# A change to a kernel

A Trainium2 kernel in Tile. Each change is traced through the code before it is run; then its result is given, and at the end why.

## The inputs

From the reference program:

~~~python
kernel_name = 'mk_macaron_d2_jaxref_r8_cc1d8a'
~~~

The reference program's inputs, by name, type and shape:

~~~text
L0_attn_in_features: float32 [8, 512, 128]
L0_attn_W_q: float32 [128, 128]
L0_attn_W_k: float32 [128, 128]
L0_attn_W_v: float32 [128, 128]
L0_attn_W_o: float32 [128, 128]
L0_ffn_router_w: float32 [128, 8]
L0_ffn_router_b: float32 [8]
L0_ffn_W1: float32 [8, 128, 512]
L0_ffn_b1: float32 [8, 512]
L0_ffn_W2: float32 [8, 512, 128]
L0_ffn_b2: float32 [8, 128]
L1_attn_rms_mix_w: float32 [128]
L1_attn_rms_ffn_w: float32 [128]
L1_attn_Wg: float32 [128, 128]
L1_attn_bg: float32 [128]
L1_attn_Wv: float32 [128, 128]
L1_attn_bv: float32 [128]
L1_attn_Wd: float32 [128, 128]
L1_attn_bd: float32 [128]
L1_attn_W_gate: float32 [384, 128]
L1_attn_W_up: float32 [384, 128]
L1_attn_W_out: float32 [128, 384]
L1_ffn_weight: float32 [128, 128]
L1_ffn_bias: float32 [128]
~~~

## The kernel

This version passes the check below. Parts that the changes do not touch are left out, as marked.

~~~python
# ... lines 1 to 4 stand in the diff
from concourse.bass import ts
from concourse._compat import with_exitstack
F32 = mybir.dt.float32
BF16 = mybir.dt.bfloat16
I32 = mybir.dt.int32
AF = mybir.ActivationFunctionType
ALU = mybir.AluOpType
AX = mybir.AxisListType
PSUM = bass.MemoryType.PSUM
P = 128
S = 512
NT = S // P
NE = 8
NFC = 4
NH, DK = 16, 8
NR = 4
# ... lines 21 to 33 stand in the diff
C_TILE = C_TRI + P
C_RESET = {}
C_MASK = C_TILE + NTX * NE
for n in SIZES:
    C_RESET[n] = C_MASK
    C_MASK += NE * n * NT
C_HEAD = C_MASK + NR
C_ALL = C_HEAD + 2 * NR
V_MIX, V_FFN, V_BG, V_BV, V_BD = range(5)
def weave(*streams):
    live = [[g, n, 0] for g, n in streams]
    while live:
        s = min(live, key=lambda v: v[2] / v[1])
        try:
            next(s[0])
            s[2] += 1
        except StopIteration:
            live.remove(s)
@with_exitstack
def kernel_body(
# ... lines 54 to 67 left out
    consts_bf: bass.AP,
    out: bass.AP,
):
    nc = tc.nc
    nb = x.shape[1] // S
    assert nb == 8
    scale = 1.0 / float(DK) ** 0.5
    cpool = ctx.enter_context(tc.tile_pool(name="const", bufs=1))
    xpool = ctx.enter_context(tc.tile_pool(name="xs", bufs=1))
    wk = ctx.enter_context(tc.tile_pool(name="wk", bufs=2))
# ... lines 78 to 84 stand in the diff
        xt = xpool.tile([P, NT, P], F32, tag=f"x{b}", name=f"x{b}")
        X.append(xt)
    def load_x(b):
        nc.sync.dma_start(
            out=X[b], in_=x[:, ts(b, S)].rearrange("p (t d) -> p t d", t=NT)
        )
    def const(name, ap, dtype=F32, eng=None):
# ... lines 92 to 151 stand in the diff
        tp = psum_row(f"tp_{name}")
        for t in range(NT):
            nc.tensor.transpose(tp[:, ts(t, P)], src[:, t, :], ident)
        return tp
    def power(v, eps, name):
        rs = small.tile([P, NT], F32, tag="rs", name=f"rs_{name}")
        nc.vector.tensor_scalar_add(rs, v, eps)
        nc.gpsimd.tensor_tensor(rs, rs, mhalf, ALU.pow)
        return rs
    def moments(src, name):
        st = small.tile([P, NT, nc.vector.BN_STATS_DIM], F32, tag="bst", name=f"st_{name}")
        mv = small.tile([P, NT, nc.vector.BN_AGGR_DIM], F32, tag="bmv", name=f"mv_{name}")
        for t in range(NT):
            nc.vector.bn_stats(out=st[:, t, :], in_=src[:, t, :])
        for t in range(NT):
            nc.vector.bn_aggr(out=mv[:, t, :], in_=st[:, t, :])
        return mv
    def normed(src, mv, rs, name, tag="u", bufs=2):
        u = wk.tile([P, NT, P], F32, tag=tag, name=f"{tag}_{name}", bufs=bufs)
        for t in range(NT):
            nc.vector.tensor_scalar(
                u[:, t, :], src[:, t, :], mv[:, t, 0:1], rs[:, t : t + 1],
                ALU.subtract, ALU.mult,
            )
        return u
    def layernorm(b, name, **kw):
# ... lines 178 to 183 stand in the diff
        if scale is None:
            nc.scalar.copy(ut, tp)
        else:
            nc.scalar.activation(ut, tp, AF.Copy, scale=scale)
        return ut
    def bcast(t, n):
        return t.unsqueeze(2).to_broadcast([P, t.shape[1], n])
    def first_of_max(l, name):
        GT = l.shape[1]
        rank = expert_rank[:, 0:GT, :]
        m = rt.tile([P, GT], F32, tag="rt_m", name=f"m_{name}")
        nc.vector.tensor_reduce(m, l, AX.X, ALU.max)
        k = rt.tile([P, GT, NE], F32, tag="rt_k", name=f"k_{name}", bufs=1)
# ... lines 197 to 203 left out
    def data_from(ins, others):
        for o in others:
            tc.add_manual_dep(
                ins.ins, o.ins.name,
                mybir.DependencyInfo(mybir.DependencyClass.Sync, mybir.DependencyReason.DATA),
                reason="rows",
            )
    def unordered(ins, key):
        tc.declare_no_dep(ins.ins, group=key, reason="rows of their own")
# ... lines 213 to 218 stand in the diff
        GT, NTL = len(bs) * NT, tiles_of(len(bs))
        restart = cst[:, C_RESET[len(bs)] : C_RESET[len(bs)] + NE * GT]
# ... lines 221 to 227 stand in the diff
            lp = psum_row(f"lp_{s}_{b}")
            for t in range(NT):
                nc.tensor.matmul(lp[:, ts(t, NE)], ut[:, ts(t, P)], rw_s, start=True, stop=True)
            nc.vector.tensor_tensor(
                lg[:, ts(n, NT), :], lp[:, 0 : NT * NE].rearrange("p (t e) -> p t e", e=NE),
                rb_s.unsqueeze(1).to_broadcast([P, NT, NE]), ALU.add,
            )
            us.append(u)
            yield
# ... lines 237 to 247 left out
        nc.tensor.matmul(in_tile, before, by_expert, start=True, stop=True)
# ... lines 249 to 258 left out
        big = 1.5 * 2.0**23
# ... lines 260 to 265 left out
        base = rt.tile([P, NE], F32, tag="rt_ba", name=f"base_{name}")
# ... lines 267 to 275 left out
        at = rt.tile([P, 2, GT], I32, tag="rt_at", name=f"at_{name}", bufs=2)
# ... lines 277 to 290 left out
        g1 = rt.tile([P, 2, GT], F32, tag="rt_g1", name=f"g1_{name}", bufs=2)
# ... lines 292 to 297 left out
        for n in range(len(bs)):
            for k in range(2):
                for t in range(NT):
                    i = n * NT + t
                    ins = nc.gpsimd.indirect_dma_start(
# ... lines 303 to 305 left out
                        bounds_check=NTL * TW - 1, oob_is_err=False,
                    )
                    scattered.append(unordered(ins, f"out{name}"))
                yield
        groups[s, g] = dict(at=at, gates=g1, eid=eid, scattered=scattered, stored=[])
    def moe_tiles(s, g):
        NTL = tiles_of(len(GROUPS[s][g]))
        state = groups[s, g]
        T = {}
# ... lines 315 to 321 stand in the diff
            xs = wk.tile([P, 2, P], F32, tag="xs", name=f"xs_{name}", bufs=4)
            ins = nc.sync.dma_start(
                out=xs, in_=rows_in[g][ts(i, TW), :].rearrange("(h p) c -> p h c", p=P)
            )
            data_from(ins, state["scattered"])
            T[i] = dict(wx=wx, xs=xs, name=name)
        def rows_turned(i):
            t = T[i]
            xp = psum_row(f"xp_{t['name']}")
            for h in range(2):
                nc.tensor.transpose(xp[:, ts(h, P)], t["xs"][:, h, :], ident)
            t["xt"] = wk.tile([P, TW], F32, tag="xt", name=f"xt_{t['name']}", bufs=3)
            nc.vector.tensor_copy(t["xt"], xp[:, 0:TW])
# ... lines 335 to 376 stand in the diff
        for i in range(3):
# ... lines 378 to 394 stand in the diff
        at, gates = state["at"], state["gates"]
        NTL = tiles_of(len(GROUPS[s][g]))
        for n, b in enumerate(GROUPS[s][g]):
            ys = []
            for k in range(2):
                y = wk.tile([P, NT, P], F32, tag=f"y{k}", name=f"y{k}_{s}_{b}")
                for t in range(NT):
                    i = n * NT + t
                    ins = nc.gpsimd.indirect_dma_start(
                        out=y[:, t, :], out_offset=None,
                        in_=rows_out[g][0 : NTL * TW, :],
                        in_offset=bass.IndirectOffsetOnAxis(ap=at[:, k, i : i + 1], axis=0),
                        bounds_check=NTL * TW - 1, oob_is_err=False,
                    )
                    data_from(ins, state["stored"])
                ys.append(y)
                yield
            for k in range(2):
                for t in range(NT):
                    i = n * NT + t
                    nc.vector.scalar_tensor_tensor(
# ... lines 416 to 438 stand in the diff
            k = roped(b, ut, wk_t, wks_t, "k")
            yield
            q = roped(b, ut, wq_t, wqs_t, "q")
            yield
            vp = psum_row(f"vp_{b}")
            for t in range(NT):
                nc.tensor.matmul(
                    vp[:, ts(t, P)], ut[:, ts(t, P)], wv_t, start=True, stop=True
# ... lines 447 to 453 stand in the diff
            b, r = units[n]
            qm = wk.tile([P, S], F32, tag="qm", name=f"qm_{b}_{r}", bufs=3)
            nc.scalar.activation(qm, Q[b]["q"], AF.Copy, scale=cst[:, C_MASK + r : C_MASK + r + 1])
            ka = wk.tile([P, S], F32, tag="ka", name=f"ka_{b}_{r}", bufs=3)
            c = C_HEAD + 2 * r
            nc.gpsimd.tensor_scalar(
# ... lines 460 to 490 stand in the diff
            st = turned(nstat[r], f"st_{b}_{r}")
# ... lines 492 to 529 stand in the diff
            hd5 = Q[b]["hd"].rearrange("p t (j r d) -> p t j r d", j=4, r=NR)
            nc.vector.tensor_tensor(
                hd5[:, :, :, r, :], av4[:, :, :, 0:DK],
                rd.to_broadcast([P, NT, 4, DK]), ALU.mult,
# ... lines 534 to 541 stand in the diff
                    y[:, ts(t, P)], ht[:, ts(t, P)], wo_t, start=True, stop=True
                )
# ... lines 544 to 601 stand in the diff
        sc = small.tile([P, 16], F32, tag="q_sc", name=f"sc_{name}")[:, 0:g]
        nc.vector.tensor_scalar(sc, am, 1.0 / 7.5, 1e-30, ALU.mult, ALU.max)
        rs = small.tile([P, 16], F32, tag="q_rs", name=f"rs_{name}")[:, 0:g]
        nc.vector.reciprocal(rs, sc)
        nsc = small.tile([P, 16], F32, tag="q_ns", name=f"nsc_{name}")[:, 0:g]
        nc.vector.tensor_scalar_mul(nsc, sc, -1.0)
        def work(k, dtype=F32):
            t = wk.tile([P, 16, FB], dtype, tag=f"a{k}", name=f"q{k}_{name}")
            return t[:, 0:g, :]
        def along(t):
            return t.unsqueeze(2).to_broadcast([P, g, FB])
        y = work(0)
        nc.gpsimd.tensor_tensor(y, src, along(rs), ALU.mult)
        iz, iv = work(1, I32), work(2, I32)
        nc.vector.tensor_scalar(
            iz, y.bitcast(I32), 0x7F800000, 0x7F800000, ALU.bitwise_xor, ALU.bitwise_and
# ... lines 618 to 632 stand in the diff
        wd = quantized(wq8_s.rearrange("p (g k) -> p g k", k=FB), P // FB, "w")
        wdp = psum_row("wdp")
        nc.tensor.transpose(wdp[:, 0:P], wd.rearrange("p g k -> p (g k)"), ident)
# ... lines 636 to 642 stand in the diff
        yield
# ... lines 644 to 649 stand in the diff
        xb = X[b].rearrange("p t d -> p (t d)")
        nc.vector.scalar_tensor_tensor(xb, yp, 0.5, xb, ALU.mult, ALU.add)
        yield
    def vec(i):
        return vec_s[:, i : i + 1]
# ... lines 655 to 717 stand in the diff
        yield from mix(b)
        yield from fp6(b, 5)
        nc.sync.dma_start(
# ... lines 721 to 732 stand in the diff
                except StopIteration:
# ... lines 734 to 758 stand in the diff
    pos = np.minimum(np.arange(S), 255).astype(np.float32)
    theta = np.float32(10000.0) ** (-2.0 * np.arange(DK // 2, dtype=np.float32) / np.float32(DK))
    ang = pos[None, :] * theta.astype(np.float32)[:, None]
    p = np.arange(P)
    pair = (p % DK) // 2
    c = np.zeros((P, C_ALL), np.float32)
    sign = np.where(p % 2 == 0, -1, 1)[:, None]
    rope = np.concatenate([np.cos(ang)[pair], np.sin(ang)[pair] * sign], axis=1)
# ... lines 767 to 769 left out
    for n, at in C_RESET.items():
# ... lines 771 to 781 left out
def kernel(**inputs):
    import numpy as np
    import concourse.bacc as bacc
    from concourse.bass_utils import run_bass_kernel_spmd
    a = {k: np.asarray(v) for k, v in inputs.items()}
    x = a["L0_attn_in_features"]
    nb = x.shape[0]
    swap = np.arange(P) ^ 1
    wq, wk, wv, wo = (a[f"L0_attn_W_{n}"] for n in "qkvo")
    c, rope, cbf = _constants()
    vecs = ["L1_attn_rms_mix_w", "L1_attn_rms_ffn_w", "L1_attn_bg", "L1_attn_bv", "L1_attn_bd"]
# ... lines 793 to 801 stand in the diff
        "rw": a["L0_ffn_router_w"],
        "rb": a["L0_ffn_router_b"],
        "wattn": np.concatenate([wq.T, wq[swap].T, wk.T, wk[swap].T, wv.T, wo.T], axis=1),
        "wmix": np.concatenate([a[n].T for n in mix], axis=1),
        "wout": a["L1_attn_W_out"].T.reshape(NGF, P, P).transpose(1, 0, 2),
        "vecs": np.stack([a[n] for n in vecs], axis=1),
        "bq": a["L1_ffn_bias"],
        "wq8": a["L1_ffn_weight"],
        "consts": c,
        "rope": rope,
# ... lines 812 to 815 left out
    for name, v in given.items():
# ... lines 817 to 819 left out
        args.append(nc.dram_tensor(f"in_{name}", v.shape, dt, kind="ExternalInput").ap())
    args.append(nc.dram_tensor("out_x", (P, nb * S), F32, kind="ExternalOutput").ap())
# ... lines 822 to 826 left out
~~~

## The check

Each version is built for the chip and then run in the instruction-level simulator with its race detector on. The run must end, and the outputs must be finite and agree with the reference within bounds. A version can fail by a data race, a semaphore race, a deadlock, NaN or inf, wrong values, a read of memory that it has not written, or a refusal by the build. The simulator fills memory that was never written with NaN and refuses most reads of bytes that still belong to an earlier tile. Tile gives a tile its slot at its first write; tiles of one tag take their slots in the order in which the code first writes them, while other ready work may be reordered; a deadlock over slots is found when the kernel is built.

## Change 1, to the kernel above

~~~diff
--- before.py
+++ after.py
@@ -1,4 +1,5 @@
 from contextlib import ExitStack
+from itertools import islice
 import concourse.bass as bass
 import concourse.tile as tile
 from concourse import mybir
@@ -21,13 +22,15 @@
 FB = 32
 NGF = 3
 TW = 256
-GROUPS = {0: [[0, 1], [2, 3, 4, 5, 6, 7]], 2: [[0, 1, 2, 3], [4, 5, 6, 7]]}
+GROUPS = {0: [[0, 1, 2], [3, 4, 5, 6, 7]], 2: [[0, 1, 2, 3, 4], [5, 6, 7]]}
 SIZES = sorted({len(g) for gs in GROUPS.values() for g in gs})
 GTX = SIZES[-1] * NT
 def tiles_of(n):
     return 2 * n * S // TW + NE - 1
 NTX = tiles_of(SIZES[-1])
-E_W1, E_W2, E_B1, E_B2, E_ALL = 0, NFC * P, 2 * NFC * P, 2 * NFC * P + NFC, 2 * NFC * P + 8
+E_W1, E_W2, E_B2, E_B1 = 0, NFC * P, 2 * NFC * P, 2 * NFC * P + P
+E_ALL = E_B1 + NFC
+NWIDE = 10
 C_ID = 0
 C_WT = C_ID + P
 C_TRI = C_WT + GTX * NE
@@ -78,7 +81,7 @@
     small = ctx.enter_context(tc.tile_pool(name="small", bufs=4))
     rt = ctx.enter_context(tc.tile_pool(name="rt", bufs=2))
     dram = ctx.enter_context(tc.tile_pool(name="dram", bufs=1, space=bass.MemoryType.DRAM))
-    p_big = ctx.enter_context(tc.tile_pool(name="p_big", bufs=3, space=PSUM))
+    p_ps = ctx.enter_context(tc.tile_pool(name="p_ps", bufs=6, space=PSUM))
     p_sm = ctx.enter_context(tc.tile_pool(name="p_sm", bufs=2, space=PSUM))
     X = []
     for b in range(nb):
@@ -92,60 +95,79 @@
         t = cpool.tile(list(ap.shape), dtype, tag=name, name=name)
         (eng or nc.sync).dma_start(out=t, in_=ap)
         return t
+    ctx.enter_context(tc.manual_schedule())
     load_x(0)
     cst = const("cst", consts)
     load_x(1)
     rw_s = const("rw_s", rw)
     rb_s = cpool.tile([P, NE], F32, tag="rb_s", name="rb_s")
     nc.sync.dma_start(out=rb_s, in_=rb.partition_broadcast(P))
+    load_x(2)
     ident = cst[:, C_ID : C_ID + P]
     expert_rank = cst[:, C_WT : C_WT + GTX * NE].rearrange("p (t e) -> p t e", e=NE)
     before = cst[:, C_TRI : C_TRI + P]
     tile_no = cst[:, C_TILE : C_TILE + NTX * NE].rearrange("p (i e) -> p i e", e=NE)
     mhalf = cpool.tile([P, NT], F32, tag="mhalf", name="mhalf")
     nc.gpsimd.memset(mhalf, -0.5)
+    zero = cpool.tile([P, P], F32, tag="zero", name="zero")
+    nc.gpsimd.memset(zero, 0.0)
     ones = cpool.tile([P, P], F32, tag="ones", name="ones")
     nc.gpsimd.memset(ones, 1.0)
-    zero = cpool.tile([P, P], F32, tag="zero", name="zero")
-    nc.gpsimd.memset(zero, 0.0)
     rows_in, rows_out = [], []
     for g in range(2):
         n = max(tiles_of(len(gs[g])) for gs in GROUPS.values()) * TW
-        t = dram.tile([n, P], F32, tag=f"rows_in{g}", name=f"rows_in{g}")
+        rows_in.append(dram.tile([n, P], F32, tag=f"rows_in{g}", name=f"rows_in{g}"))
+        rows_out.append(dram.tile([n, P], F32, tag=f"rows_out{g}", name=f"rows_out{g}"))
+    def clear_rows(g):
+        n = rows_in[g].shape[0]
         nc.sync.dma_start(
-            out=t.rearrange("(n p) c -> p n c", p=P),
+            out=rows_in[g].rearrange("(n p) c -> p n c", p=P),
             in_=zero.unsqueeze(1).to_broadcast([P, n // P, P]),
         )
-        rows_in.append(t)
-        t = dram.tile([n, P], F32, tag=f"rows_out{g}", name=f"rows_out{g}")
-        rows_out.append(t)
-        if g == 0:
-            for b in range(2, nb):
-                load_x(b)
+    clear_rows(0)
+    for b in range(3, nb):
+        load_x(b)
+    def const_tile(name, ap, dtype=F32):
+        return cpool.tile(list(ap.shape), dtype, tag=name, name=name)
+    rest_of_consts = {}
+    for name, ap, dtype in (
+        ("rope", rope, F32), ("wattn", wattn, F32), ("cbf", consts_bf, BF16),
+        ("vec", vecs, F32), ("wq8", wq8, F32), ("wmix", wmix, F32), ("wout", wout, F32),
+    ):
+        rest_of_consts[name] = (const_tile(f"{name}_s", ap, dtype), ap)
+    rope_s, wattn_s, cbf, vec_s, wq8_s, wmix_s, wout_s = (t for t, _ in rest_of_consts.values())
+    half_bq = cpool.tile([P, P], F32, tag="half_bq", name="half_bq")
+    half_vec = cpool.tile([P, 2], F32, tag="half_vec", name="half_vec")
+    def load_rest():
+        clear_rows(1)
+        for t, ap in rest_of_consts.values():
+            nc.sync.dma_start(out=t, in_=ap)
+        nc.sync.dma_start(out=half_bq, in_=bq.partition_broadcast(P))
     nstat, vpad = [], []
+    for r in range(NR):
+        nstat.append(cpool.tile([P, NT, P], F32, tag=f"nstat{r}", name=f"nstat{r}"))
+    for k in range(2):
+        vpad.append(cpool.tile([P, NT * NH, 32], F32, tag=f"vpad{k}", name=f"vpad{k}"))
     def clear_for_attention():
-        for r in range(NR):
-            t = cpool.tile([P, NT, P], F32, tag=f"nstat{r}", name=f"nstat{r}")
-            tc.keep_in_program_order(nc.gpsimd.memset(t, 0.0))
-            nstat.append(t)
-        for k in range(2):
-            t = cpool.tile([P, NT * NH, 32], F32, tag=f"vpad{k}", name=f"vpad{k}")
-            tc.keep_in_program_order(nc.gpsimd.memset(t, 0.0))
-            tc.keep_in_program_order(nc.gpsimd.memset(t[:, :, DK : DK + 1], 1.0))
-            vpad.append(t)
-    rope_s = const("rope_s", rope)
-    cbf = const("cbf", consts_bf, BF16)
-    wattn_s = const("wattn_s", wattn)
-    vec_s = const("vec_s", vecs)
-    wq8_s = const("wq8_s", wq8)
-    wmix_s = const("wmix_s", wmix)
-    wout_s = const("wout_s", wout)
-    half_bq = cpool.tile([P, P], F32, tag="half_bq", name="half_bq")
-    nc.sync.dma_start(out=half_bq, in_=bq.partition_broadcast(P))
-    nc.gpsimd.tensor_scalar_mul(half_bq, half_bq, 0.5)
+        for t in nstat:
+            nc.gpsimd.memset(t, 0.0)
+            yield
+        for t in vpad:
+            nc.gpsimd.memset(t, 0.0)
+            yield
+            nc.gpsimd.memset(t[:, :, DK : DK + 1], 1.0)
+            yield
+        nc.gpsimd.tensor_scalar_mul(half_bq, half_bq, 0.5)
+        nc.gpsimd.tensor_scalar_mul(half_vec[:, 0:1], vec_s[:, V_BG : V_BG + 1], 0.5)
+        nc.gpsimd.tensor_scalar_mul(half_vec[:, 1:2], vec_s[:, V_BD : V_BD + 1], 0.5)
+        yield
     cos, sin = rope_s[:, 0:S], rope_s[:, S : 2 * S]
     ident_bf, neg_nm = cbf[:, 0:P], cbf[:, P : 2 * P]
     wq_t, wqs_t, wk_t, wks_t, wv_t, wo_t = (wattn_s[:, ts(i, P)] for i in range(6))
+    def bank(name):
+        return p_ps.tile([P, S], F32, tag="ps", name=name)
+    def wide(name, dtype=F32):
+        return wk.tile([P, E_ALL], dtype, tag="wide", name=name, bufs=NWIDE)
     def psum_row(name):
         return p_sm.tile([P, S], F32, tag="sm", name=name)
     def turned(src, name):
@@ -178,6 +200,16 @@
         mv = moments(X[b], name)
         rs = power(mv[:, :, 1], 1e-5, name)
         return normed(X[b], mv, rs, name, **kw)
+    def normed_act(src, mv, rs, name, tag="u"):
+        nb_ = small.tile([P, NT], F32, tag="nbias", name=f"nb_{tag}_{name}")
+        nc.vector.scalar_tensor_tensor(nb_, mv[:, :, 0], -1.0, rs, ALU.mult, ALU.mult)
+        u = wk.tile([P, NT, P], F32, tag=tag, name=f"{tag}_{name}", bufs=5 if tag == "um" else 4)
+        for t in range(NT):
+            nc.scalar.activation(
+                u[:, t, :], src[:, t, :], AF.Identity,
+                scale=rs[:, t : t + 1], bias=nb_[:, t : t + 1],
+            )
+        return u
     def by_feature(src, name, scale=None):
         tp = turned(src, name)
         ut = wk.tile([P, S], F32, tag="uT", name=f"uT_{name}")
@@ -213,6 +245,7 @@
         tc.add_to_no_dep_group(key, ins.ins)
         return ins
     groups = {}
+    done = set()
     def moe_front(s, g):
         name = f"{s}_{g}"
         bs = GROUPS[s][g]
@@ -221,7 +254,12 @@
         lg = rt.tile([P, GT, NE], F32, tag="rt_l", name=f"lg_{name}")
         us = []
         for n, b in enumerate(bs):
-            u = layernorm(b, f"{s}_{b}", tag="um", bufs=6)
+            while s > 0 and (s - 1, b) not in done:
+                yield
+            mv = moments(X[b], f"{s}_{b}")
+            rs = power(mv[:, :, 1], 1e-5, f"{s}_{b}")
+            yield
+            u = normed_act(X[b], mv, rs, f"{s}_{b}", tag="um")
             yield
             ut = by_feature(u, f"{s}_{b}")
             yield
@@ -315,7 +353,7 @@
         def load(i):
             name = f"{s}_{g}_{i}"
             e = nc.sync.value_load(state["eid"][0:1, i : i + 1], min_val=0, max_val=NE - 1)
-            wx = wk.tile([P, E_ALL], F32, tag="wx", name=f"wx_{name}", bufs=5)
+            wx = wide(f"wx_{name}")
             nc.sync.dma_start(
                 out=wx, in_=wexp[bass.ds(e, 1), :, :].rearrange("o p c -> p (o c)")
             )
@@ -335,42 +373,40 @@
         def first(i):
             t = T[i]
             wx = t["wx"]
-            hp = p_big.tile([P, NFC, TW], F32, tag="big", name=f"hp_{t['name']}")
-            hs = wk.tile([P, NFC, TW], F32, tag="hs", name=f"hs_{t['name']}", bufs=2)
-            for fc in range(NFC):
-                nc.tensor.matmul(
-                    hp[:, fc, :], wx[:, E_W1 + fc * P : E_W1 + (fc + 1) * P], t["xt"],
-                    start=True, stop=True,
-                )
-            for fc in range(NFC):
-                bias = wx[:, E_B1 + fc : E_B1 + fc + 1]
-                if fc % 2 == 0:
-                    nc.scalar.activation(hs[:, fc, :], hp[:, fc, :], AF.Relu, bias=bias)
-                else:
-                    nc.vector.tensor_scalar(
-                        hs[:, fc, :], hp[:, fc, :], bias, 0.0, ALU.add, ALU.max
+            hs = wide(f"hs_{t['name']}")[:, 0 : NFC * TW].rearrange("p (f n) -> p f n", f=NFC)
+            for half in range(2):
+                hp = bank(f"hp{half}_{t['name']}").rearrange("p (f n) -> p f n", f=2)
+                for k in range(2):
+                    fc = 2 * half + k
+                    nc.tensor.matmul(
+                        hp[:, k, :], wx[:, E_W1 + fc * P : E_W1 + (fc + 1) * P], t["xt"],
+                        start=True, stop=True,
                     )
+                for k in range(2):
+                    fc = 2 * half + k
+                    bias = wx[:, E_B1 + fc : E_B1 + fc + 1]
+                    if fc < 3:
+                        nc.scalar.activation(hs[:, fc, :], hp[:, k, :], AF.Relu, bias=bias)
+                    else:
+                        nc.vector.tensor_scalar(
+                            hs[:, fc, :], hp[:, k, :], bias, 0.0, ALU.add, ALU.max
+                        )
             t["hs"] = hs
         def second(i):
-            t = T[i]
+            t = T.pop(i)
             wx = t["wx"]
-            yp = p_big.tile([P, NFC, TW], F32, tag="big", name=f"yp_{t['name']}")
-            for fc in range(NFC):
-                nc.tensor.matmul(
-                    yp[:, 0, :], wx[:, E_W2 + fc * P : E_W2 + (fc + 1) * P],
-                    t["hs"][:, fc, :], start=(fc == 0), stop=(fc == NFC - 1),
-                )
-            t["yb"] = wk.tile([P, TW], F32, tag="yb", name=f"yb_{t['name']}", bufs=3)
-            nc.scalar.activation(
-                t["yb"], yp[:, 0, :], AF.Identity, bias=wx[:, E_B2 : E_B2 + 1]
-            )
-        def back(i):
-            t = T.pop(i)
-            yt = psum_row(f"yt_{t['name']}")
+            yp = bank(f"yp_{t['name']}")[:, 0:TW].rearrange("p (h d) -> p h d", h=2)
             for h in range(2):
-                nc.tensor.transpose(yt[:, ts(h, P)], t["yb"][:, ts(h, P)], ident)
+                for fc in range(NFC):
+                    nc.tensor.matmul(
+                        yp[:, h, :], t["hs"][:, fc, ts(h, P)],
+                        wx[:, E_W2 + fc * P : E_W2 + (fc + 1) * P],
+                        start=(fc == 0), stop=(fc == NFC - 1),
+                    )
             yo = wk.tile([P, 2, P], F32, tag="yo", name=f"yo_{t['name']}", bufs=3)
-            nc.vector.tensor_copy(yo, yt[:, 0:TW].rearrange("p (h d) -> p h d", h=2))
+            nc.vector.tensor_tensor(
+                yo, yp, wx[:, E_B2:E_B1].unsqueeze(1).to_broadcast([P, 2, P]), ALU.add
+            )
             state["stored"].append(nc.sync.dma_start(
                 out=rows_out[g][ts(i, TW), :].rearrange("(h p) c -> p h c", p=P), in_=yo
             ))
@@ -378,17 +414,15 @@
             load(i)
         rows_turned(0)
         yield
-        for i in range(NTL + 2):
+        for i in range(NTL + 1):
+            if i < NTL:
+                first(i)
+            if i + 1 < NTL:
+                rows_turned(i + 1)
+            if i >= 1:
+                second(i - 1)
             if i + 3 < NTL:
                 load(i + 3)
-            if i < NTL:
-                first(i)
-            if 0 <= i - 2:
-                back(i - 2)
-            if i + 1 < NTL:
-                rows_turned(i + 1)
-            if 0 <= i - 1 < NTL:
-                second(i - 1)
             yield
     def moe_combine(s, g):
         state = groups.pop((s, g))
@@ -416,23 +450,30 @@
                         X[b][:, t, :], ys[k][:, t, :], gates[:, k, i : i + 1], X[b][:, t, :],
                         ALU.mult, ALU.add,
                     )
+            done.add((s, b))
             yield
     def attention(bs, s):
         units = [(b, r) for b in bs for r in range(NR)]
+        N = len(units)
+        PIECES_A = [[(3, 0)], [(2, 0), (0, 3 * P)], [(1, 0)]]
+        PIECES_C = [[(0, 0)], [(1, 0), (3, 3 * P)], [(2, 0)]]
         Q = {}
         U = {}
         def roped(b, ut, w_a, w_b, n):
-            pa = p_big.tile([P, 2, S], F32, tag="big", name=f"pp_{n}_{b}")
-            nc.tensor.matmul(pa[:, 0, :], w_a, ut, start=True, stop=True)
-            nc.tensor.matmul(pa[:, 1, :], w_b, ut, start=True, stop=True)
-            ta = wk.tile([P, S], F32, tag=f"a{4 if n == 'q' else 5}", name=f"ta_{n}_{b}")
-            nc.vector.tensor_tensor(ta, pa[:, 0, :], cos, ALU.mult)
-            tb = wk.tile([P, S], F32, tag="a0", name=f"tb_{n}_{b}")
-            nc.vector.tensor_tensor(tb, pa[:, 1, :], sin, ALU.mult)
+            pa, pb = bank(f"pa_{n}_{b}"), bank(f"pb_{n}_{b}")
+            nc.tensor.matmul(pa, w_a, ut, start=True, stop=True)
+            nc.tensor.matmul(pb, w_b, ut, start=True, stop=True)
+            ta = wk.tile([P, S], F32, tag=f"a{0 if n == 'q' else 1}", name=f"ta_{n}_{b}")
+            nc.vector.tensor_tensor(ta, pa, cos, ALU.mult)
+            tb = wk.tile([P, S], F32, tag="a2", name=f"tb_{n}_{b}")
+            nc.vector.tensor_tensor(tb, pb, sin, ALU.mult)
             nc.gpsimd.tensor_tensor(ta, ta, tb, ALU.add)
             return ta
         def pre(b):
-            u = layernorm(b, f"{s}_{b}")
+            mv = moments(X[b], f"{s}_{b}")
+            rs = power(mv[:, :, 1], 1e-5, f"{s}_{b}")
+            yield
+            u = normed_act(X[b], mv, rs, f"{s}_{b}", tag="um")
             yield
             ut = by_feature(u, f"{s}_{b}")
             yield
@@ -447,7 +488,7 @@
                 )
             v = vpad[b % 2]
             nc.scalar.copy(v[:, :, 0:DK], vp.rearrange("p (a d) -> p a d", d=DK))
-            hd = wk.tile([P, NT, P], F32, tag="a2", name=f"hd_{b}")
+            hd = wk.tile([P, NT, P], F32, tag="a3", name=f"hd_{b}")
             Q[b] = dict(q=q, k=k, v=v, hd=hd)
             yield
         def masked(n):
@@ -460,31 +501,26 @@
                 ka, Q[b]["k"], cst[:, c : c + 1], cst[:, c + 1 : c + 2], ALU.mult, ALU.add
             )
             U[n] = dict(qm=qm, ka=ka, pms={})
-        def heads(name, stat, mov, m, lo, hi, stop):
-            pair = []
-            for jp in range(2):
-                sc = p_big.tile([P, 2, S], F32, tag="big", name=f"{name}_{jp}")
-                for k in range(2):
-                    rows = slice(32 * (2 * jp + k), 32 * (2 * jp + k) + 32)
-                    nc.tensor.matmul(
-                        sc[:, k, 0 : hi - lo], stat[rows, ts(m, P)], mov[rows, lo:hi],
-                        start=True, stop=stop,
-                    )
-                pair.append(sc)
-            return pair
-        def maxima(n, i):
+        def scores(sc, h, stat, mov, m, lo, hi, at, stop):
+            rows = slice(32 * h, 32 * h + 32)
+            nc.tensor.matmul(
+                sc[:, at : at + hi - lo], stat[rows, ts(m, P)], mov[rows, lo:hi],
+                start=True, stop=stop,
+            )
+        def maxima(n, p, h):
             b, r = units[n]
-            w = (i + 1) * P
-            pair = heads(f"sa_{b}_{r}_{i}", U[n]["qm"], Q[b]["k"], i, 0, w, False)
-            for sc in pair:
-                for k in range(2):
-                    nc.tensor.matmul(
-                        sc[:, k, w - P : w], ident_bf, neg_nm, start=False, stop=True
-                    )
-            for jp, sc in enumerate(pair):
-                at = 64 * jp + DK * ((r + 1) % NR)
+            sc = bank(f"sa_{b}_{r}_{p}_{h}")
+            c = 32 * h + DK * ((r + 1) % NR)
+            for i, at in PIECES_A[p]:
+                w = (i + 1) * P
+                scores(sc, h, U[n]["qm"], Q[b]["k"], i, 0, w, at, False)
+                nc.tensor.matmul(
+                    sc[:, at + w - P : at + w], ident_bf, neg_nm, start=False, stop=True
+                )
+            for i, at in PIECES_A[p]:
                 nc.vector.tensor_reduce(
-                    nstat[r][:, i, at : at + 33 : 32], sc[:, :, 0:w], AX.X, ALU.max, negate=True
+                    nstat[r][:, i, c : c + 1], sc[:, at : at + (i + 1) * P],
+                    AX.X, ALU.max, negate=True,
                 )
         def shifted(n):
             b, r = units[n]
@@ -492,38 +528,44 @@
             qa = wk.tile([P, S], F32, tag="qa", name=f"qa_{b}_{r}", bufs=3)
             nc.vector.tensor_tensor(qa, U[n]["qm"], st, ALU.add)
             U[n]["qa"] = qa
-        def weights(n, m):
+        def weights(n, p, h):
             b, r = units[n]
-            w = S - m * P
-            pair = heads(f"sb_{b}_{r}_{m}", U[n]["ka"], U[n]["qa"], m, m * P, S, True)
-            pms = []
-            for jp, sc in enumerate(pair):
-                pm = wk.tile([P, 2, S], F32, tag="pm", name=f"pm_{b}_{r}_{m}_{jp}", bufs=5)
-                nc.scalar.activation(pm[:, :, 0:w], sc[:, :, 0:w], AF.Exp, scale=scale)
-                nc.gpsimd.affine_select(
-                    out=pm[:, :, 0:P], in_=pm[:, :, 0:P], pattern=[[0, 2], [1, P]],
-                    compare_op=ALU.is_ge, fill=0.0, base=0, channel_multiplier=-1,
+            sc = bank(f"sb_{b}_{r}_{p}_{h}")
+            for m, at in PIECES_C[p]:
+                scores(sc, h, U[n]["ka"], U[n]["qa"], m, m * P, S, at, True)
+            pms = U[n]["pms"]
+            if (p, h // 2) not in pms:
+                pms[p, h // 2] = wide(f"pm_{b}_{r}_{p}_{h // 2}")[:, 0 : 2 * S].rearrange(
+                    "p (k n) -> p k n", k=2
                 )
-                pms.append(pm)
-            U[n]["pms"][m] = pms
-        def values(n, m):
+            pm = pms[p, h // 2]
+            w = S if p < 2 else 2 * P
+            nc.scalar.activation(pm[:, h % 2, 0:w], sc[:, 0:w], AF.Exp, scale=scale)
+            if h % 2 == 1:
+                for _, at in PIECES_C[p]:
+                    dg = pm[:, :, at : at + P]
+                    nc.gpsimd.affine_select(
+                        out=dg, in_=dg, pattern=[[0, 2], [1, P]],
+                        compare_op=ALU.is_ge, fill=0.0, base=0, channel_multiplier=-1,
+                    )
+        def values(n):
             b, r = units[n]
-            if m == 0:
-                U[n]["av"] = psum_row(f"av_{b}_{r}")
-            av, pms = U[n]["av"], U[n]["pms"].pop(m)
-            w = S - m * P
-            for j in range(4):
-                nc.tensor.matmul(
-                    av[32 * j : 32 * j + 32, m * P :],
-                    Q[b]["v"][:, m * NH + NR * j + r, :],
-                    pms[j // 2][:, j % 2, 0:w],
-                    start=(m == 0), stop=(m == NT - 1),
-                )
+            av = psum_row(f"av_{b}_{r}")
+            for p in range(3):
+                for m, at in PIECES_C[p]:
+                    for j in range(4):
+                        nc.tensor.matmul(
+                            av[32 * j : 32 * j + 32, m * P :],
+                            Q[b]["v"][:, m * NH + NR * j + r, :],
+                            U[n]["pms"][p, j // 2][:, j % 2, at : at + S - m * P],
+                            start=(m == 0), stop=(m == 2),
+                        )
+            avs = wk.tile([P, NT, P], F32, tag="a4", name=f"avs_{b}_{r}")
+            nc.scalar.copy(avs.rearrange("p t d -> p (t d)"), av)
+            U[n]["avs"] = avs
         def divided(n):
             b, r = units[n]
-            avs = wk.tile([P, NT, P], F32, tag="a1", name=f"avs_{b}_{r}")
-            nc.scalar.copy(avs.rearrange("p t d -> p (t d)"), U[n]["av"])
-            avt = turned(avs, f"avt_{b}_{r}")
+            avt = turned(U[n]["avs"], f"avt_{b}_{r}")
             av4 = avt.rearrange("p (t j d) -> p t j d", t=NT, j=4)
             rd = small.tile([P, NT, 4, 1], F32, tag="rd", name=f"rd_{b}_{r}")
             nc.vector.reciprocal(rd, av4[:, :, :, DK : DK + 1])
@@ -534,8 +576,9 @@
             )
             del U[n]
         def post(b):
-            ht = wk.tile([P, S], F32, tag="a3", name=f"ht_{b}")
+            ht = wk.tile([P, S], F32, tag="uT", name=f"ht_{b}")
             nc.scalar.copy(ht, turned(Q[b]["hd"], f"hd_{b}"))
+            yield
             y = psum_row(f"y_{b}")
             for t in range(NT):
                 nc.tensor.matmul(
@@ -544,58 +587,39 @@
             xb = X[b].rearrange("p t d -> p (t d)")
             nc.vector.tensor_tensor(xb, xb, y, ALU.add)
             del Q[b]
-        yield from pre(bs[0])
+            done.add((1, b))
+            yield
+        for _ in pre(bs[0]):
+            yield
         masked(0)
-        for i in range(NT):
-            maxima(0, i)
-            yield
-        shifted(0)
-        masked(1)
-        maxima(1, 0)
-        maxima(1, 1)
-        yield
-        N = len(units)
-        nxt = None
-        for n in range(N):
-            b, r = units[n]
-            if r == 0 and bs.index(b) + 1 < len(bs):
-                nxt = pre(bs[bs.index(b) + 1])
-            def ahead():
-                if nxt is not None:
-                    next(nxt, None)
-            weights(n, 0)
-            if n + 1 < N:
-                maxima(n + 1, 2)
-            if n > 0:
-                values(n - 1, NT - 1)
-                divided(n - 1)
-                if r == 0:
-                    post(units[n - 1][0])
-            ahead()
-            yield
-            weights(n, 1)
-            if n + 1 < N:
-                maxima(n + 1, 3)
-            values(n, 0)
-            yield
-            weights(n, 2)
-            if n + 1 < N:
-                shifted(n + 1)
-            if n + 2 < N:
-                masked(n + 2)
-                maxima(n + 2, 0)
-            values(n, 1)
-            ahead()
-            yield
-            weights(n, 3)
-            if n + 2 < N:
-                maxima(n + 2, 1)
-            values(n, 2)
-            yield
-        values(N - 1, NT - 1)
-        divided(N - 1)
-        post(bs[-1])
-        yield
+        side = []
+        for t in range(-4, 3 * N + 6):
+            if t >= 0 and t % 12 == 0 and t // 12 + 1 < len(bs):
+                side.append(pre(bs[t // 12 + 1]))
+            if (t + 6) % 3 == 0 and 0 < (t + 6) // 3 < N:
+                masked((t + 6) // 3)
+            a, c = t + 4, t
+            for h in range(4):
+                if a < 3 * N:
+                    maxima(a // 3, a % 3, h)
+                if 0 <= c < 3 * N:
+                    weights(c // 3, c % 3, (h + 2) % 4)
+                if h == 1:
+                    if (t + 1) % 3 == 0 and 0 <= (t + 1) // 3 < N:
+                        shifted((t + 1) // 3)
+                    if t >= 4 and (t - 4) % 3 == 0 and (t - 4) // 3 < N:
+                        divided((t - 4) // 3)
+            if t >= 3 and t % 3 == 0 and (t - 3) // 3 < N:
+                values((t - 3) // 3)
+            if t >= 14 and (t - 2) % 12 == 0:
+                side.append(post(bs[(t - 2) // 12 - 1]))
+            for g in list(side):
+                if next(g, side) is side:
+                    side.remove(g)
+            yield
+        for g in side:
+            for _ in g:
+                yield
     def quantized(src, g, name):
         am = small.tile([P, 16], F32, tag="q_am", name=f"am_{name}")[:, 0:g]
         nc.vector.tensor_reduce(am, src, AX.X, ALU.max, apply_absolute_value=True)
@@ -618,15 +642,15 @@
         )
         nc.vector.tensor_scalar(iz, iz, 0x40000000, 0x01000000, ALU.min, ALU.add)
         nc.vector.tensor_scalar(iv, iz, -1.0, 0x7F000000, ALU.mult, ALU.add)
-        z = work(3)
-        nc.vector.tensor_tensor(z, y, iz.bitcast(F32), ALU.mult)
-        r, d = work(4), work(5)
+        z = iz.bitcast(F32)
+        nc.vector.tensor_tensor(z, y, z, ALU.mult)
+        r = work(3)
         big = 1.5 * 2.0**23
         nc.vector.tensor_scalar(r, z, big, big, ALU.add, ALU.subtract)
-        nc.gpsimd.tensor_tensor(d, r, z, ALU.subtract)
-        nc.vector.scalar_tensor_tensor(r, d, 0.5, r, ALU.is_ge, ALU.subtract)
-        nc.vector.tensor_tensor(z, r, iv.bitcast(F32), ALU.mult)
-        nc.gpsimd.tensor_tensor(y, z, along(nsc), ALU.mult)
+        nc.gpsimd.tensor_tensor(z, r, z, ALU.subtract)
+        nc.vector.scalar_tensor_tensor(r, z, 0.5, r, ALU.is_ge, ALU.subtract)
+        nc.vector.tensor_tensor(r, r, iv.bitcast(F32), ALU.mult)
+        nc.gpsimd.tensor_tensor(y, r, along(nsc), ALU.mult)
         return y
     wd_t = cpool.tile([P, P], F32, tag="wd_t", name="wd_t")
     def fp6_weight():
@@ -636,7 +660,10 @@
         nc.scalar.copy(wd_t, wdp[:, 0:P])
     def fp6(b, s):
         name = f"{s}_{b}"
-        u = layernorm(b, name)
+        mv = moments(X[b], name)
+        rs = power(mv[:, :, 1], 1e-5, name)
+        yield
+        u = normed_act(X[b], mv, rs, name, tag="um")
         nc.gpsimd.tensor_tensor(
             X[b], X[b], half_bq.unsqueeze(1).to_broadcast([P, NT, P]), ALU.add
         )
@@ -644,6 +671,7 @@
         xd = quantized(u.rearrange("p t (g k) -> p (t g) k", k=FB), S // FB, name)
         yield
         xt = by_feature(xd.rearrange("p (t g) k -> p t (g k)", t=NT), f"xd_{name}")
+        yield
         yp = psum_row(f"yp_{name}")
         for t in range(NT):
             nc.tensor.matmul(yp[:, ts(t, P)], xt[:, ts(t, P)], wd_t, start=True, stop=True)
@@ -655,63 +683,68 @@
     def mix(b):
         mv = moments(X[b], f"m_{b}")
         rs = power(mv[:, :, 1], 1e-5, f"m_{b}")
-        u = normed(X[b], mv, rs, f"m_{b}")
+        yield
+        u = normed_act(X[b], mv, rs, f"m_{b}", tag="um")
         r2 = small.tile([P, NT], F32, tag="r2", name=f"r2_{b}")
         nc.vector.tensor_tensor(r2, rs, rs, ALU.mult)
         nc.vector.tensor_tensor(r2, r2, mv[:, :, 1], ALU.mult)
         rr = power(r2, 1e-6, f"ma_{b}")
         nc.vector.tensor_tensor(rr, rr, rs, ALU.mult)
-        xn = normed(X[b], mv, rr, f"m_{b}", tag="xn")
+        yield
+        xn = normed_act(X[b], mv, rr, f"m_{b}", tag="xn")
         yield
         xnt = by_feature(xn, f"xn_{b}", scale=vec(V_MIX))
         yield
-        def gate(i, func, bias, n):
+        def gate(i, bias, half, n):
             pg = psum_row(f"pg{n}_{b}")
             nc.tensor.matmul(pg, wmix_s[:, ts(i, P)], xnt, start=True, stop=True)
-            t = wk.tile([P, S], F32, tag=f"a{i}", name=f"gt{n}_{b}")
-            nc.scalar.activation(t, pg, func, bias=vec(bias))
+            t = wk.tile([P, S], F32, tag=("qm", "ka", "qa")[i], name=f"gt{n}_{b}", bufs=3)
+            nc.scalar.activation(t, pg, AF.Tanh, bias=bias, scale=half)
             return t
-        d = gate(2, AF.Sigmoid, V_BD, "d")
-        g = gate(0, AF.Sigmoid, V_BG, "g")
-        vv = gate(1, AF.Tanh, V_BV, "v")
-        nc.vector.tensor_scalar(d, d, 0.998, 0.001, ALU.mult, ALU.add)
-        nc.gpsimd.tensor_tensor(g, g, vv, ALU.mult)
-        h = wk.tile([P, NT, P], F32, tag="a3", name=f"scan_{b}")
+        d = gate(2, half_vec[:, 1:2], 0.5, "d")
+        g = gate(0, half_vec[:, 0:1], 0.5, "g")
+        yield
+        vv = gate(1, vec(V_BV), 1.0, "v")
+        nc.vector.tensor_scalar(d, d, 0.499, 0.5, ALU.mult, ALU.add)
+        nc.vector.scalar_tensor_tensor(g, g, 1.0, vv, ALU.add, ALU.mult)
+        h = wk.tile([P, NT, P], F32, tag="ka", name=f"scan_{b}", bufs=3)
         nc.vector.tensor_tensor_scan(
             h.rearrange("p t d -> p (t d)"), d, g, 0.0, ALU.mult, ALU.add
         )
         yield
         uf = u.rearrange("p t d -> p (t d)")
-        nc.vector.tensor_tensor(uf, uf, turned(h, f"h_{b}"), ALU.add)
+        nc.vector.scalar_tensor_tensor(uf, turned(h, f"h_{b}"), 0.5, uf, ALU.mult, ALU.add)
         nc.gpsimd.tensor_tensor(X[b], X[b], u, ALU.add)
         mv = moments(u, f"f_{b}")
         r2 = small.tile([P, NT], F32, tag="r2", name=f"r2f_{b}")
         nc.vector.tensor_tensor(r2, mv[:, :, 0], mv[:, :, 0], ALU.mult)
         nc.vector.tensor_tensor(r2, r2, mv[:, :, 1], ALU.add)
         rr = power(r2, 1e-6, f"mb_{b}")
-        xf = wk.tile([P, NT, P], F32, tag="xn", name=f"xf_{b}")
+        yield
+        xf = wk.tile([P, NT, P], F32, tag="xn", name=f"xf_{b}", bufs=4)
         nc.vector.tensor_tensor(xf, u, bcast(rr, P), ALU.mult)
         yield
         xft = by_feature(xf, f"xf_{b}", scale=vec(V_FFN))
         yield
         sgs = []
         for f in range(NGF):
-            pg = p_big.tile([P, 2, S], F32, tag="big", name=f"gu_{b}_{f}")
-            nc.tensor.matmul(pg[:, 0, :], wmix_s[:, ts(3 + f, P)], xft, start=True, stop=True)
-            nc.tensor.matmul(pg[:, 1, :], wmix_s[:, ts(6 + f, P)], xft, start=True, stop=True)
-            sg = wk.tile([P, S], F32, tag=f"a{f}", name=f"silu_{b}_{f}")
-            nc.scalar.activation(sg, pg[:, 0, :], AF.Silu)
-            nc.vector.tensor_tensor(sg, sg, pg[:, 1, :], ALU.mult)
+            pg, pu = bank(f"gt_{b}_{f}"), bank(f"up_{b}_{f}")
+            nc.tensor.matmul(pg, wmix_s[:, ts(3 + f, P)], xft, start=True, stop=True)
+            nc.tensor.matmul(pu, wmix_s[:, ts(6 + f, P)], xft, start=True, stop=True)
+            sg = wk.tile([P, S], F32, tag=("qm", "ka", "qa")[f], name=f"silu_{b}_{f}", bufs=3)
+            nc.scalar.activation(sg, pg, AF.Silu)
+            nc.vector.tensor_tensor(sg, sg, pu, ALU.mult)
             sgs.append(sg)
             yield
         yo = psum_row(f"yo_{b}")
-        for f in range(NGF):
-            nc.tensor.matmul(yo, wout_s[:, f, :], sgs[f], start=(f == 0), stop=(f == NGF - 1))
-        ys = wk.tile([P, NT, P], F32, tag="a4", name=f"ys_{b}")
-        nc.scalar.copy(ys.rearrange("p t d -> p (t d)"), yo)
-        yield
+        for t in range(NT):
+            for f in range(NGF):
+                nc.tensor.matmul(
+                    yo[:, ts(t, P)], sgs[f][:, ts(t, P)], wout_s[:, f, :],
+                    start=(f == 0), stop=(f == NGF - 1),
+                )
         xb = X[b].rearrange("p t d -> p (t d)")
-        nc.vector.tensor_tensor(xb, xb, turned(ys, f"ys_{b}"), ALU.add)
+        nc.vector.tensor_tensor(xb, xb, yo, ALU.add)
         yield
     def tail(b):
         yield from fp6(b, 3)
@@ -721,12 +754,13 @@
             out=out[:, ts(b, S)].rearrange("p (t d) -> p t d", t=NT), in_=X[b]
         )
     def tails(bs):
-        pend = [tail(b) for b in bs]
+        pend = list(bs)
         live = []
-        step = 0
+        step = 6
         while pend or live:
-            if pend and len(live) < 2 and step % 8 == 0:
-                live.append(pend.pop(0))
+            if pend and len(live) < 4 and step >= 6 and (2, pend[0]) in done:
+                live.append(tail(pend.pop(0)))
+                step = 0
             for g in list(live):
                 try:
                     next(g)
@@ -734,25 +768,32 @@
                     live.remove(g)
             step += 1
             yield
+    def then(*gens):
+        for g in gens:
+            yield from g
     def front(s, g):
         return moe_front(s, g), 5 * len(GROUPS[s][g]) + 2
     def tiles(s, g):
         return moe_tiles(s, g), tiles_of(len(GROUPS[s][g])) + 3
     def comb(s, g):
         return moe_combine(s, g), 3 * len(GROUPS[s][g])
-    g0, g1 = GROUPS[2]
-    ATTN, TAIL = 16 * 4 + 10, 9 * 4
+    first_tiles = moe_tiles(0, 0)
     weave(front(0, 0))
-    clear_for_attention()
-    weave(tiles(0, 0), front(0, 1))
-    weave(tiles(0, 1), comb(0, 0))
-    weave((attention(g0, 1), ATTN), comb(0, 1))
+    next(first_tiles)
+    load_rest()
+    weave((first_tiles, 20), front(0, 1))
+    attend = attention(list(range(nb)), 1)
+    weave(
+        tiles(0, 1),
+        (then(moe_combine(0, 0), clear_for_attention(), islice(attend, 8)), 27),
+    )
     fp6_weight()
-    weave((attention(g1, 1), ATTN), (moe_front(2, 0), ATTN))
+    weave((islice(attend, 60), 60), comb(0, 1))
+    weave((attend, 52), (moe_front(2, 0), 52))
     weave(tiles(2, 0), front(2, 1))
-    weave(tiles(2, 1), comb(2, 0))
-    weave(comb(2, 1), (tails(g0), TAIL))
-    weave((tails(g1), 1))
+    rest = tails(GROUPS[2][0] + GROUPS[2][1])
+    weave(tiles(2, 1), (moe_combine(2, 0), 30), (islice(rest, 16), 16))
+    weave((moe_combine(2, 1), 12), (rest, 40))
 def _constants():
     import ml_dtypes
     import numpy as np
@@ -793,9 +834,9 @@
     mix = ["L1_attn_Wg", "L1_attn_Wv", "L1_attn_Wd", "L1_attn_W_gate", "L1_attn_W_up"]
     wexp = np.zeros((NE, P, E_ALL), np.float32)
     wexp[:, :, E_W1:E_W2] = a["L0_ffn_W1"]
-    wexp[:, :, E_W2:E_B1] = a["L0_ffn_W2"].reshape(NE, NFC, P, P).transpose(0, 2, 1, 3).reshape(NE, P, NFC * P)
-    wexp[:, :, E_B1:E_B2] = a["L0_ffn_b1"].reshape(NE, NFC, P).transpose(0, 2, 1)
-    wexp[:, :, E_B2] = a["L0_ffn_b2"]
+    wexp[:, :, E_W2:E_B2] = a["L0_ffn_W2"].reshape(NE, NFC, P, P).transpose(0, 2, 1, 3).reshape(NE, P, NFC * P)
+    wexp[:, :, E_B1:E_ALL] = a["L0_ffn_b1"].reshape(NE, NFC, P).transpose(0, 2, 1)
+    wexp[:, :, E_B2:E_B1] = a["L0_ffn_b2"][:, None, :]
     given = {
         "x": x.reshape(nb, NT, P, P).transpose(2, 0, 1, 3).reshape(P, nb * S),
         "wexp": wexp,
~~~

### Trace

**1. Hunks, in order.**
- Imports and constants: `islice`; groups of 3 and 5 blocks; `E_ALL` = 1156; `NWIDE` = 10.
- Pools: `p_ps` 6 banks plus `p_sm` 2 banks.
- Setup: `tc.manual_schedule()`; constants are split into tiles and a later `load_rest`; `clear_for_attention` becomes a generator.
- Norms: `normed_act` on ScalarE, tag `um` with 5 slots.
- `moe_front`: waits on `done` and yields more often.
- Expert tiles: `wx` and `hs` in tag `wide`; the second matmul emits token rows.
- Attention: one bank per head and piece; one run over 8 blocks.
- `quantized`: tags a0 to a3. `fp6` and `mix`: more yields, Tanh gates.
- `tails`: up to 4 live, 6 ticks apart. Driver weaves and `wexp` packing change.

**2. Constants and layouts.** `E_W2:E_B2` is 512 columns, `E_B2:E_B1` is 128 and `E_B1:E_ALL` is 4, and the packing writes exactly these. `tiles_of(5)` = 27 and `tiles_of(3)` = 19. `clear_rows` covers 27·256 rows in each buffer. `load_rest()` writes `rope_s`, `vec_s` and `half_bq` before `clear_for_attention` or attention reads them. The named bytes all have writers.

**3. Expert second matmul.** With `hs[:, fc, ts(h, P)]` stationary and W2 moving, the output is tokens by features, and the bias row broadcasts over partitions. Could `start` at h=1 spoil h=0? The Trainium skill's PSUM page says that `first_mm` clears bits over the bank and keeps data. The h=0 group has already finished all four `fc`, so it is safe. The loop over `t` then `f` in `mix` has the same form.

**4. Attention pieces.** `PIECES_A[1]` puts i=2 in columns 0:384 and i=0 in 384:512. Each mask matmul follows its own score, before the next `start`. `PIECES_C[1]` fills 384+128. `values` visits m = 0, 1, 3, 2; m=0 opens each quadrant and the rest add. Each head has its own bank, so different 32-row tiles do not share one.

**5. Attention timing.** `pre(1)` starts at t=0 and its sixth step, at t=5, sets `Q[1]`; `masked(4)` runs at t=6. `divided(3)` is at t=13 and `post(0)` starts at t=14. For the last unit, `values(31)` is at t=96, `divided(31)` at 97 and `post` at 98, inside the range up to 101. `ka` has at most three live tiles and `pm` at most 8 of 10. These fit.

**6. Reads of X.** `pre(3)` is at t=24, attend step 27 of 60 in that weave, when about 6 of 15 combine steps are out; block 3 is complete after 3. `pre(4)` and `pre(5)` are similar, and `pre(6)` follows the weave. Program order is correct.

**7. Tag `um` while attention overlaps `moe_front(2,0)`.** Attend resumes at t=58. `pre(7)` takes its tile at step 16 and reads it at step 17. The front takes tiles at steps 2, 6, 10, 14 and 18. Four are held plus the one of `pre(7)`, and the fifth front tile follows that release. Five slots suffice.

**8. Tails, local steps.** `fp6` yields five times: moments, norm, `quantized`, `by_feature`, matmul. `mix` takes steps 6 to 18: `xnt` is made at 9 and read at 10 and 11; `xft` is made at 14 and read at 15, 16 and 17. The second `fp6` takes 19 to 23, with `by_feature` at 22 and the read at 23. So `uT` is live in [4,5], [9,11], [14,17] and [22,23]. `by_feature` gives it no `bufs`, so it has the two slots of `wk`.

**9. Alignment.** `step` goes to 0 on a start and one is added in the same tick, so starts are 6 ticks apart when `(2, b)` is done. Blocks 0 to 4 are done by the end of the first tails weave. Tails 0 to 3 therefore start at s, s+6, s+12 and s+18, and `len(live) < 4` allows the fourth.

**10. First overlap, s+15.** Tail 0 is at 16, tail 1 at 10, tail 2 at 4. Tail 2's `nc.scalar.copy(ut, tp)` wants a third `uT` slot. Does it lock? Its transposes are the last PE work of the tick. Next on PE are tail 0's f=2 matmuls, the last readers of `xft`; banks are free. They run and release the slot. The overlap only waits.

**11. Second overlap, s+21.** Tail 0 is at 22, tail 1 at 16, tail 2 at 10, tail 3 at 4. The two `uT` slots hold tail 1's `xft` (until its step 17) and tail 2's `xnt` (until its step 11, `vv = gate(1, ...)`). Both last reads come in the next tick.
- Tail 0: PE transposes into one `p_sm` bank; the ScalarE copy into `uT` waits for a slot.
- Tail 1: its matmuls run in `p_ps`; its Silu queues behind that copy.
- Tail 2: `d` takes the second `p_sm` bank, and its Tanh also queues behind the copy. The `g` matmul then needs a third `p_sm` bank.

Tail 0's bank is released only by the blocked copy, and the `d` bank only by the Tanh behind it. PE stops at `g`, so the next-tick reads that would free `uT` never issue. This is a closed cycle between ScalarE and PE if each engine keeps code order.

**12. Can reordering open it?** Moving the Tanh ahead of the copy would. But `tc.manual_schedule()` now encloses everything, and the `keep_in_program_order` calls were dropped, which fits engines following code order. Its exact rule is not printed. The Trainium skill calls the ScalarE queue strict FIFO, so only the build's order could avoid the cycle.

**13. Remaining tail tags.** `a0` has two live results, `ka` three at tail steps 17 and 11, `um` at most four, and `bmv` and `rs` under four. These fit. Tanh gating matches: 0.499·tanh+0.5 equals 0.998·sigmoid+0.001, and the missing half of `g` returns as 0.5 on the linear scan.

**14. Weighing.** Arithmetic, layouts and accumulation groups close. The fault is `uT` with two slots while four tails need up to four, tied to two `p_sm` banks. Under code order it is met on every build, before any run. The forecast is a slot deadlock found by the build, with doubt only over how far manual scheduling may reorder.

Verdict before the run: it deadlocks (chance of passing: 35 in 100).

### Result

The version deadlocked.

~~~text
DeadlockException: Deadlock detected!
Tile uT_xd_5_0_11498 (needed by I-11499, InstTensorCopy from kernel.py::217) is waiting for a slot of tag 'uT' of pool 'wk' (bufs=2); all of that tag's slots are held by uT_xf_1_11410, uT_xn_2_11461.
Tile pgg_2_11511 (needed by I-11512, InstMatmult from kernel.py::700) is waiting for a slot of tag 'sm' of pool 'p_sm' (bufs=2); all of that tag's slots are held by pgd_2_11507, tp_xd_5_0_11493.
If the tiles on a line above must be live at the same time, raise bufs= for their tag or give some of them another tag.
  line 863, in kernel: with tile.TileContext(nc) as tc:
~~~

## Trying a fix

Step 11 found it: `uT_xd_5_0` waits behind `uT_xf_1` and `uT_xn_2`, both of the `bufs=2` slots; `pgg_2` waits behind `pgd_2` and `tp_xd_5_0` in `sm`. The overlapping tails 0, 1 and 2 set it off. `fp6` needs transposed tiles outside `uT`; `a4` is idle then.

~~~diff
--- before.py
+++ after.py
@@ -211,7 +211,7 @@
             )
         return u
-    def by_feature(src, name, scale=None):
+    def by_feature(src, name, scale=None, tag="uT"):
         tp = turned(src, name)
-        ut = wk.tile([P, S], F32, tag="uT", name=f"uT_{name}")
+        ut = wk.tile([P, S], F32, tag=tag, name=f"{tag}_{name}")
         if scale is None:
             nc.scalar.copy(ut, tp)
@@ -671,5 +671,5 @@
         xd = quantized(u.rearrange("p t (g k) -> p (t g) k", k=FB), S // FB, name)
         yield
-        xt = by_feature(xd.rearrange("p (t g) k -> p t (g k)", t=NT), f"xd_{name}")
+        xt = by_feature(xd.rearrange("p (t g) k -> p t (g k)", t=NT), f"xd_{name}", tag="a4")
         yield
         yp = psum_row(f"yp_{name}")
~~~

With starts at least 6 ticks apart, `a4` holds at most one tile from tail steps 4 to 5 and one from 22 to 23. `uT` holds at most one from 9 to 11 and one from 14 to 17. Two slots each suffice, and SBUF use does not grow. Attention has finished with `a4`. The tail's other tags also close in code order. What remains is a race or wrong value that the deadlock hid. Chance of passing: 85 in 100.

The patched version passed the check.

The run confirms that moving the `fp6` tiles to `a4` cures the fault, with four tails and the 6-tick starts kept. It was not run on a chip. It gives up the separation of `a4`: `fp6` now shares its two slots with attention's `avs`. "`fp6` needs transposed tiles outside `uT`" is too strong, since the message also offers more `bufs`; whether space allows that was not tried.

## Why change 1 failed

The deciding rule is from the message: a tile waits while every slot of its tag is held. Later reads alone do not close a cycle, as the first overlap shows. Here the waiting copy keeps `tp_xd_5_0` in one `sm` bank, and the Tanh that would free `pgd_2` from the other stands behind that copy on ScalarE. So the matmul into `pgg_2` waits, and on PE the matmuls that would free a `uT` slot stand behind it in code order. Before the change, `len(live) < 2` and `step % 8 == 0` allowed two tails, and each has at most one live `uT` tile, so two slots were enough.

On a chip. The build stops while the instructions are being ordered, so no program exists and nothing reaches a chip.

The trace in hindsight. Steps 8, 9 and 11 decided it: the `uT` live ranges, the 6-tick starts and the line-up of the local steps. Recounted, `fp6` yields five times and `mix` thirteen, which puts the second `fp6` copy at tail step 22.

The doubt in step 12, whether reordering could open the cycle, is settled for this build: its order did not. Step 12 is wrong that moving the Tanh ahead of the copy would open it, if PE keeps code order. In the next tick tail 0 comes first, and its step 23 matmuls read the tile that the copy has yet to write. They stand ahead of tail 1's step 17 and tail 2's step 11 matmuls, which would free the `uT` slots. Step 10's claim that the earlier overlap only waits fits the message, which names a later one. Step 5's figures for `ka` and `pm`, and several in step 13, were stated without the count being shown; the patched version's pass bears out that their slots suffice.

To carry over. When a change raises how many generators run interleaved, line up their local steps at the start offset and count live tiles per tag, including tags that take the pool's default `bufs`. Then check whether anything that the slot's releasing reads must get past on their engine needs the waiting copy: a matmul that reads its output, or one that wants a PSUM bank held by it or by work behind it.
